# A change to a kernel

A Trainium2 kernel in raw Bass for eight cores. Each change is traced through the code before it is run; then its result is given, and at the end why.

## The inputs

From the reference program:

~~~python
kernel_name = 'mk_audio_tower_d1_tok_audfeat512_r4_d1e34b'
~~~

The reference program's inputs, by name, type and shape, before any split over the cores:

~~~text
x: float32 [32, 256, 23]
L0_tok_W: float32 [128, 115]
L0_tok_b: float32 [128]
L0_tok_gamma: float32 [128]
L0_tok_beta: float32 [128]
L0_attn_W_dq: float32 [128, 64]
L0_attn_W_uq: float32 [64, 128]
L0_attn_W_qr: float32 [64, 16]
L0_attn_W_dkv: float32 [128, 85]
L0_attn_W_ukv: float32 [85, 256]
L0_attn_W_kr: float32 [128, 16]
L0_attn_W_o: float32 [128, 128]
L0_attn_q_ln_g: float32 [64]
L0_attn_q_ln_b: float32 [64]
L0_attn_kv_ln_g: float32 [85]
L0_attn_kv_ln_b: float32 [85]
L0_ffn_gw1: float32 [128, 64]
L0_ffn_gb1: float32 [64]
L0_ffn_gw2: float32 [64, 8]
L0_ffn_gb2: float32 [8]
L0_ffn_we1: float32 [8, 128, 256]
L0_ffn_be1: float32 [8, 256]
L0_ffn_we2: float32 [8, 256, 128]
L0_ffn_be2: float32 [8, 128]
~~~

## The kernel

This version passes the check below. Parts that the changes do not touch are left out, as marked.

~~~python
from contextlib import ExitStack
import numpy as np
import concourse.bass as bass
from concourse import mybir
F32 = mybir.dt.float32
F32R = mybir.dt.float32r
BF16 = mybir.dt.bfloat16
ALU = mybir.AluOpType
ACT = mybir.ActivationFunctionType
AX = mybir.AxisListType
CORES = 8
B_ALL, T_IN, D_IN = 32, 256, 23
B = B_ALL // CORES
CTX = 5
T = T_IN - (CTX - 1)
# ... lines 16 to 18 left out
D = 128
N_TOK = B * T
CH = 2 * T
N_CH = N_TOK // CH
CONV_CH = B_ALL * T // CH
CT = CH // TILE
HEADS, DH, R = 8, 16, 2
DQ = DH + R
Q_PROJ, KV_PROJ = D // 2, 2 * D // 3
ROT = HEADS * R
EXPERTS, HID = 8, 256
# ... lines 30 to 33 left out
PROJ_W = 3 * D + 4 * ROT
STAT_W = D + Q_PROJ + KV_PROJ + 1
FRAME_PARTS = (1, 1, 2, 3, 3, 3, 3)
RING = 3
# ... lines 38 to 44 stand in the diff
PREPARED = 10
# ... lines 46 to 54 stand in the diff
    views, at = {}, 0
    for name, rows, cols in pack:
        views[name] = tile[0:rows, at:at + cols]
        at += cols
    return views
def wait(eng, sem, value):
    if value > 0:
        eng.wait_ge(sem, value)
def build(nc, A, out):
    ctx = ExitStack()
    with ctx:
        def sb(name, shape, dt=F32, where=ctx):
            return where.enter_context(nc.sbuf_tensor(name, shape, dt))
        def sem(name):
            return ctx.enter_context(nc.semaphore(name))
        h = sb("h", [D, N_TOK])
        pack = sb("pack", [128, width(PACK)])
        ffn_pack = sb("ffn_pack", [128, width(FFN_PACK)])
        token_pack = sb("token_pack", [TILE, width(TOKEN_PACK)])
        conv_in = sb("conv_in", [128, D + 3])
# ... lines 75 to 81 stand in the diff
        w1_hi = sb("w1_hi", [D, EXPERTS * HID], F32R)
        w1_lo = sb("w1_lo", [D, EXPERTS * HID], F32R)
        w2_hi = sb("w2_hi", [D, EXPERTS * HID], F32R)
        w2_lo = sb("w2_lo", [D, EXPERTS * HID], F32R)
# ... lines 86 to 109 left out
        rt = [sb(f"rt{i}", [TILE, CT, EXPERTS]) for i in range(6)]
        rs = sb("rs", [TILE, 6, CT])
        cat = sb("cat", [TILE, CT, 2 * EXPERTS], F32R)
        comb_t = [sb(f"comb_t{c}", [2 * EXPERTS, CH], F32R) for c in range(N_CH)]
# ... lines 114 to 121 stand in the diff
        stack = [sb(f"stack{i}", [128, 2, 4, T], F32R) for i in range(2)]
# ... lines 123 to 138 stand in the diff
        with ExitStack() as conv_mem:
            def cb(name, shape, dt=F32):
                return sb(name, shape, dt, conv_mem)
            frames = cb("frames", [K_PAD, B_ALL * T])
            relu_own = cb("relu_own", [D, N_TOK])
            relu_other = [cb(f"relu_other{i}", [D, CH]) for i in range(RING)]
# ... lines 145 to 155 left out
        o_feat = sb("o_feat", [D, T])
        with ExitStack() as square_mem:
            squares = sb("squares", [TILE, 2 * B, STAT_W], where=square_mem)
        stack.append(sb("stack2", [128, 2, 4, T], F32R))
# ... lines 160 to 166 stand in the diff
        eye_bf, mask = masks[:, 0, :], masks[:, 1:5, :]
        ps = ctx.enter_context(nc.psum_tensor("ps", [128, 8, 512], F32))
        def bank(k, rows, cols, at=0):
            return ps[0:rows, k, at:at + cols]
        def spread_bank(n):
            return BC if n < EXPERTS else BC + n % 2
        TR = 0
# ... lines 174 to 194 stand in the diff
            return relu_own[:, c * CH:c * CH + CH] if c < N_CH else relu_other[c % RING][:, :]
        def group_tiles(g):
            return slice(2 * GROUPS[g][0], 2 * GROUPS[g][1])
        def group(x, g):
            return x[:, GROUPS[g][0] * T:GROUPS[g][1] * T]
        def chunk(x, c):
            return x[:, c * CH:c * CH + CH]
        block = ctx.enter_context(nc.Block())
        @block.sync
        def _(sp):
            at = 0
            for n, s_part_in in zip(FRAME_PARTS, s_frames):
                cols = slice(at * CH, (at + n) * CH)
                sp.dma_start(frames[:, cols], A["frames"][:, cols]).then_inc(s_part_in, 16)
                at += n
            sp.dma_start(pick_raw[:, :, :], A["pick"]).then_inc(s_pick, 16)
            sp.dma_start(token_pack[:, :], A["token_pack"]).then_inc(s_token, 16)
            sp.dma_start(masks[:, :, :], A["masks"]).then_inc(s_masks, 16)
            sp.dma_start(w1_raw[:, :], A["we1"]).then_inc(s_raw1, 16)
            sp.dma_start(w2_raw[:, :], A["we2"]).then_inc(s_raw2, 16)
            sp.dma_start(ffn_pack[:, :], A["ffn_pack"]).then_inc(s_ffn_in, 16)
            for b in range(B):
                p = b % 2
                sp.wait_ge(s_mt_out, b + 1)
                for half in range(2):
                    row = SLOT * half + STACK
                    sp.dma_start(stack[b % 3][row:row + 1, 0, :, :].bitcast(F32),
                                 neg_max_t[p][4 * half:4 * half + 4, :].bitcast(F32)).then_inc(s_m_dma[p], 16)
            for c in range(N_CH):
# ... lines 224 to 230 stand in the diff
        @block.gpsimd
        def _(pool):
            pool.memset(held[:, :], 0.0)
            pool.memset(cell[:, 0:1], 0.0).then_inc(s_cell, 1)
            pool.memset(cell[:, 1:2], 1.0).then_inc(s_cell, 1)
# ... lines 236 to 240 left out
            pool.wait_ge(s_cell, 2)
            pool.wait_ge(s_pool_c, 3)
            for b in range(2):
                for side in range(2):
                    fill = cell[:, side:side + 1].rearrange("p (a b c) -> p a b c", a=1, b=1)
                    pool.tensor_copy(slots[b][:, :, side, :, STACK:],
                                     fill.to_broadcast([TILE, 2, HEADS, SLOT - STACK])).then_inc(s_pool_c, 1)
# ... lines 248 to 269 left out
            def split_weights(k):
# ... lines 271 to 275 left out
                cols = slice(k % W_PIECES * n, k % W_PIECES * n + n)
                pool.tensor_copy(hi[:, cols], raw[:, cols]).then_inc(s_wsplit, 1)
                pool.wait_ge(s_wsplit, 2 * k + 1)
                pool.tensor_tensor(lo[:, cols], raw[:, cols], hi[:, cols].bitcast(F32), ALU.subtract)\
                    .then_inc(s_wsplit, 1)
            def rotate(b):
# ... lines 282 to 284 left out
                pool.tensor_tensor(ra, ra, trig, ALU.mult).then_inc(s_pool, 1)
                pool.wait_ge(s_pool, b + 1)
                rr = rope[q][:, :, :, :, :].rearrange("p t s a (h r) -> p (t s) a h r", r=R)
                pool.tensor_tensor(x_tok[q][:, :, :, :, DH:].rearrange("p t s h r -> p (t s) h r"),
                                   rr[:, :, 0], rr[:, :, 1], ALU.add).then_inc(s_rope, 1)
            def causal(b, parts):
                p = b % 2
                for k in parts:
                    units, t = ((2, p1[p][:, :, :, :]), (4, p0[p][:, 0:2, :, 0:TILE]), (6, p0[p][:, 2:4, :, 0:TILE]))[k]
                    wait(pool, s_masked, 3 * b + k)
# ... lines 295 to 317 left out
            rotate(1)
            for k in range(8, 11):
                split_weights(k)
            pool.wait_ge(s_ffn_in, 16)
# ... lines 322 to 327 stand in the diff
                if i >= 2:
                    causal(i - 2, (2,))
                split_weights(9 + 2 * i)
                if i + 1 < B:
                    split_weights(10 + 2 * i)
                causal(i - 1, (0, 1))
# ... lines 334 to 357 stand in the diff
            act.dma_start(conv_in[:, :], A["conv_in"]).then_inc(s_conv_in, 16)
            act.dma_start(pack[:, :], A["pack"]).then_inc(s_pack, 16)
            act.wait_ge(s_cell, 2)
            act.activation(warm[:, 0:1], cell[:, 1:2], ACT.Sqrt)
            act.wait_ge(s_conv_in, 16)
            for c in range(CONV_CH):
# ... lines 364 to 366 left out
                act.activation(relu_out(c), bank(c % 4, D, CH), ACT.Relu, bias=conv_bias).then_inc(s_relu, 1)
# ... lines 368 to 375 left out
            act.activation(stat_hi[:, :], bank(4, D, STAT_W), ACT.Identity).then_inc(s_fold_hi, 1)
            act.wait_ge(s_fold, 3)
            act.activation(proj_hi[:, :], bank(5, D, PROJ_W), ACT.Identity).then_inc(s_fold_hi, 1)
# ... lines 379 to 381 left out
            for g in range(len(GROUPS)):
                act.activation(group(hs_hi, g), group(relu_own, g), ACT.Identity, scale=vecs[:, 8:9],
                               bias=vecs[:, 9:10]).then_inc(s_hs_hi, 1)
# ... lines 385 to 392 left out
            def slots_high(b):
# ... lines 394 to 396 left out
                wait(act, s_tr, 4 * (b - 1))
                if b == 0:
                    act.wait_ge(s_pool_c, 3 + 4 + B)
# ... lines 400 to 416 left out
            def exp(b, u):
                half, k = u % 2, u // 2
# ... lines 419 to 424 left out
            def values_out(b):
                act.wait_ge(s_pv, b + 1)
                wait(act, s_ot, b)
                act.activation(o_sb[:, :, :], bank(M0, D, 2 * T).rearrange("p (a b) -> p a b", a=2), ACT.Identity)\
                    .then_inc(s_o_out, 1)
            def feat_out(b):
                act.wait_ge(s_nt, b + 1)
                wait(act, s_wo, b)
                act.activation(o_feat[:, :], bank(M1, D, T), ACT.Identity).then_inc(s_nt_out, 1)
            def gate_square(c):
                act.wait_ge(s_cen, c + 1)
                act.activation(sq2[:, :, :], bank(G[c], TILE, 4 * D).rearrange("p (a b) -> p a b", a=4), ACT.Square,
                               scale=float(D ** -0.5)).then_inc(s_sq2, 1)
            def gate_high(c):
                act.wait_ge(s_xt, c + 1)
                act.activation(chunk(xh, c), bank(G[c], D, CH), ACT.Identity).then_inc(s_xh, 1)
            def gate_relu(c):
                act.wait_ge(s_gate, c + 1)
                wait(act, s_logit, c)
                act.activation(gh[0:64, :], bank(G[c], 64, CH), ACT.Relu, bias=gb1).then_inc(s_gh, 1)
            def router_exp(c):
                act.wait_ge(s_router, R_END * c + R_EXP)
                act.activation(rt[0][:, :, :], rt[1][:, :, :], ACT.Exp).then_inc(s_rexp, 1)
            def router_tanh(c):
                act.wait_ge(s_router, R_END * c + R_DIFF)
                act.activation(rs[:, 4, :], rs[:, 3, :], ACT.Tanh, scale=0.5).then_inc(s_rexp, 1)
            def combine_out(c):
                act.wait_ge(s_ct, c + 1)
                act.activation(comb_t[c][:, :], bank(G[c], 2 * EXPERTS, CH), ACT.Identity).then_inc(s_ct_out, 1)
# ... lines 454 to 506 left out
            def gelu(n):
                e, p = n % EXPERTS, n % 3
                wait(act, s_low0, n - 2)
                wait(act, s_low1, n - 2)
                for half in range(2):
# ... lines 512 to 545 stand in the diff
            count = {}
            def link(ins, s=s_prep):
                count[s] = count.get(s, 0) + 1
                ins.then_inc(s, 1)
# ... lines 550 to 556 left out
            V.tensor_reduce(vecs[:, 11:12], wdq, AX.X, ALU.add).then_inc(s_rowsum, 1)
            V.tensor_reduce(vecs[:, 13:14], wdkv[:, 0:KV_PROJ], AX.X, ALU.add).then_inc(s_rowsum, 1)
            for c in range(CONV_CH):
                dve.wait_ge(s_relu, c + 1)
                V.bn_stats(bn[:, c, :], relu_out(c)).then_inc(s_bn, 1)
                if c == FOLD + 1:
                    dve.wait_ge(s_fold, 1)
                    V.tensor_copy(yq_t[:, :], bank(6, Q_PROJ, D)).then_inc(s_fold_lo, 1)
                    V.tensor_copy(yk_t[:, :], bank(6, KV_PROJ, D, D)).then_inc(s_fold_lo, 1)
# ... lines 566 to 571 left out
            V.tensor_scalar(v, var, EPS, None, ALU.add).then_inc(s_bn, 1)
            V.tensor_scalar(neg, mean, -1.0, None, ALU.mult).then_inc(s_prep, 1)
# ... lines 574 to 579 left out
            V.tensor_tensor(gr, r, gamma, ALU.mult).then_inc(s_prep, 1)
# ... lines 581 to 584 left out
            V.scalar_tensor_tensor(vecs[:, 9:10], vecs[:, 8:9], neg, beta, op0=ALU.mult, op1=ALU.add).then_inc(s_bn, 1)
# ... lines 586 to 646 left out
            def neg_maximum(b, u):
                half, k = u % 2, u // 2
# ... lines 649 to 653 left out
                V.tensor_reduce(dst, src, AX.X, ALU.max, negate=True).then_inc(s_max, 1)
            def normalise(b):
                dve.wait_ge(s_ot, b + 1)
                wait(dve, s_nt, b)
                o = bank(M1, TILE, 512).rearrange("p (a c) -> p a c", c=32)
                V.reciprocal(o_rec[:, :, :], o[:, :, DH:DH + 1]).then_inc(s_rec, 1)
                dve.wait_ge(s_rec, b + 1)
                V.tensor_tensor(o_tok[:, :, :].rearrange("p t (a d) -> p (t a) d", d=DH), o[:, :, 0:DH],
                                o_rec[:, :, :].to_broadcast([TILE, 16, DH]), ALU.mult).then_inc(s_o_norm, 1)
            def residual(b):
                dve.wait_ge(s_wo, b + 1)
                hb = h[:, b * T:(b + 1) * T]
                V.scalar_tensor_tensor(hb, bank(M0, D, T), o_bias[:, :], hb, op0=ALU.add, op1=ALU.add)\
                    .then_inc(s_resid, 1)
            def gate_var(c):
                dve.wait_ge(s_sq2, c + 1)
                V.tensor_reduce(st2[:, 0, :], sq2[:, :, :], AX.X, ALU.add).then_inc(s_chain2, 1)
                dve.wait_ge(s_chain2, 4 * c + 1)
                V.tensor_scalar(st2[:, 3, :], st2[:, 0, :], EPS, None, ALU.add).then_inc(s_var2, 1)
            def gate_rstd(c):
                r, w, v = (st2[:, k, :] for k in (1, 2, 3))
                dve.wait_ge(s_pow, c + 1)
                V.tensor_tensor(w, r, r, ALU.mult).then_inc(s_chain2, 1)
                dve.wait_ge(s_chain2, 4 * c + 2)
                V.scalar_tensor_tensor(w, w, -0.5, v, op0=ALU.mult, op1=ALU.mult).then_inc(s_chain2, 1)
                dve.wait_ge(s_chain2, 4 * c + 3)
                V.scalar_tensor_tensor(r, w, 1.5, r, op0=ALU.add, op1=ALU.mult).then_inc(s_chain2, 1)
            def gate_norm(c):
                dve.wait_ge(s_chain2, 4 * c + 4)
                wait(dve, s_xt, c)
                V.tensor_tensor(xn[:, :, :], bank(G[c], TILE, 4 * D).rearrange("p (a b) -> p a b", a=4),
                                st2[:, 1, :].rearrange("p (a b) -> p a b", b=1).to_broadcast([TILE, CT, D]),
                                ALU.mult).then_inc(s_xn, 1)
# ... lines 687 to 690 left out
            def router(c, ops):
                shape = [TILE, CT, EXPERTS]
                logits = bank(G[c], TILE, CT * EXPERTS).rearrange("p (t e) -> p t e", e=EXPERTS)
                t = [x[:, :, :] for x in rt]
                r = [rs[:, k, :] for k in range(6)]
                ranks = rank.rearrange("p (a e) -> p a e", a=1).to_broadcast(shape)
# ... lines 697 to 704 stand in the diff
                        return V.tensor_tensor(sel, sel, ranks, ALU.mult)
                    if k == 3:
                        return V.tensor_reduce(tmp, sel, AX.X, ALU.max)
                    return V.tensor_tensor(sel, sel, over(tmp), ALU.is_equal)
                for k in ops:
                    if k == 0:
                        dve.wait_ge(s_logit, c + 1)
                        op = V.tensor_reduce(r[0], logits, AX.X, ALU.max)
                    else:
                        dve.wait_ge(s_router, R_END * c + k)
                    if k == 1:
# ... lines 716 to 735 stand in the diff
                        op = V.tensor_scalar(r[2], r[4], 0.5, 0.5, ALU.mult, ALU.add)
                    elif k == 19:
                        op = V.tensor_tensor(t[0], t[3], over(r[1]), ALU.mult)
                    elif k == 20:
                        op = V.tensor_tensor(t[1], t[5], over(r[2]), ALU.mult)
                    elif k == 21:
                        op = V.tensor_tensor(t[2], t[0], t[1], ALU.add)
                    elif k == 22:
                        wait(dve, s_ct, c)
# ... lines 745 to 793 left out
            residual(B - 3)
            gate_var(0)
            gate_rstd(0)
            gate_norm(0)
            gate_low(0)
# ... lines 799 to 867 stand in the diff
            def three(dst, w_hi, w_lo, x_hi, x_lo, first=True, last=True):
                mm(dst, w_hi, x_hi, start=first, stop=False)
                mm(dst, w_hi, x_lo, start=False, stop=False)
                return mm(dst, w_lo, x_hi, start=False, stop=last)
            def fold():
# ... lines 873 to 886 left out
                mm(bank(7, D, 1, 300), wk_raw[:, D:], kv_gb[:, 1:2], start=True, stop=True).then_inc(s_fold, 1)
# ... lines 888 to 894 left out
            for c in range(CONV_CH):
                if c in first_of:
                    pe.wait_ge(first_of[c], 16)
                wait(pe, s_relu, c - 3)
                mm(bank(c % 4, D, CH), conv_w, chunk(frames, c), start=True, stop=True).then_inc(s_conv, 1)
                if c == FOLD:
                    pe.wait_ge(s_prepared, PREPARED)
                    mm(bank(6, Q_PROJ, D), wdq, centre, start=True, stop=True)
                    mm(bank(6, KV_PROJ, D, D), wdkv[:, 0:KV_PROJ], centre, start=True, stop=True).then_inc(s_fold, 1)
            fold()
            keep_warm(WARM[5], M0)
            def stat(g):
# ... lines 907 to 909 left out
                for j in range(tiles.start, tiles.stop):
                    t = slice(j * TILE, (j + 1) * TILE)
                    last = three(bank(j, TILE, STAT_W), hs_hi[:, t], hs_lo[:, t], stat_hi[:, :], stat_lo[:, :])
                last.then_inc(s_stat, 1)
            def project(b):
# ... lines 915 to 920 left out
                for t in range(2):
                    tt = slice(b * T + t * TILE, b * T + (t + 1) * TILE)
                    last = three(bank(Y[b] + t, TILE, PROJ_W), hs_hi[:, tt], hs_lo[:, tt], proj_hi[:, :], proj_lo[:, :])
                last.then_inc(s_proj, 1)
            def to_stack(b, k):
# ... lines 926 to 931 left out
                for t in range(2):
                    wait(pe, (s_tr_act, s_tr_dve)[t], 2 * b + k)
                    for j in range(4):
                        src = slots[b % 2][:, t, 1 - k, 2 * j:2 * j + 2, :].rearrange("p h d -> p (h d)")
                        last = mm(bank(TR + t, D, TILE, j * TILE), src, eye_r[:, :], start=True, stop=True)
                    last.then_inc(s_tr, 1)
            def score(b, u):
                half, k, st = u % 2, u // 2, stack[b % 3]
# ... lines 940 to 961 left out
            def score_t(b, u):
                half, k, st = u % 2, u // 2, stack[b % 3]
# ... lines 964 to 970 left out
                if k == 0:
                    dst = bank(P + half, TILE, 4 * TILE).rearrange("p (a b) -> p a b", a=4)
                    for j in range(4):
                        last = mm(dst[:, j], st[rows, 1, j, TILE:], st[rows, 0, j, TILE:], start=True, stop=True)
                else:
                    dst = bank(P + half, TILE, 2 * T).rearrange("p (a b) -> p a b", a=2)
                    for j in range(2):
                        m = 2 * k - 2 + j
                        last = mm(dst[:, j], st[rows, 1, m, 0:TILE], st[rows, 0, m, :], start=True, stop=True)
                last.then_inc(s_st, 1)
            def max_t(b):
                pe.wait_ge(s_max, 6 * b + 6)
                for t in range(2):
                    last = nc.tensor.transpose(bank(S, HEADS, TILE, t * TILE),
# ... lines 985 to 987 left out
            def values(b):
# ... lines 989 to 996 left out
                for g in range(2):
# ... lines 998 to 1000 left out
                    for j in range(4):
                        last = mm(o[32 * j:32 * j + 32, g, TILE:], v_ones[b][:, 1, 4 * g + j, :],
                                  p1[q][:, j, g, :], start=False, stop=True, skip_group_check=True)
                last.then_inc(s_pv, 1)
            def values_t(b):
# ... lines 1006 to 1008 left out
                for t in range(2):
                    for g in range(2):
                        last = nc.tensor.transpose(bank(M1, TILE, D, (2 * t + g) * D),
                                                   o_sb[:, g, t * TILE:t * TILE + TILE], eye)
                last.then_inc(s_ot, 1)
            def normed_t(b):
                pe.wait_ge(s_o_norm, b + 1)
                for t in range(2):
                    last = nc.tensor.transpose(bank(M1, D, TILE, t * TILE), o_tok[:, t, :], eye[0:TILE, 0:TILE])
                last.then_inc(s_nt, 1)
            def output(b):
                pe.wait_ge(s_nt_out, b + 1)
                mm(bank(M0, D, T), wo_t, o_feat[:, :], start=True, stop=True).then_inc(s_wo, 1)
            def gate_centre(c):
                pe.wait_ge(s_resid, 2 * c + 2)
                if c == 0:
                    pe.wait_ge(s_tr_act, 2 * B)
                    pe.wait_ge(s_tr_dve, 2 * B)
                for j in range(CT):
                    t = slice(c * CH + j * TILE, c * CH + (j + 1) * TILE)
                    last = mm(bank(G[c], TILE, D, j * D), h[:, t], centre, start=True, stop=True)
                last.then_inc(s_cen, 1)
            def gate_t(c):
                pe.wait_ge(s_xn, c + 1)
                for j in range(CT):
                    last = nc.tensor.transpose(bank(G[c], D, TILE, j * TILE), xn[:, j, :], eye[0:TILE, 0:TILE])
                last.then_inc(s_xt, 1)
            def gate(c):
                pe.wait_ge(s_xl, c + 1)
                if c == 0:
                    pe.wait_ge(s_gsplit, 2)
                three(bank(G[c], 64, CH), gw1_hi[:, :], gw1_lo[:, :], chunk(xh, c), chunk(xl, c)).then_inc(s_gate, 1)
            def logits(c):
                pe.wait_ge(s_gh, c + 1)
                for j in range(CT):
                    last = mm(bank(G[c], TILE, EXPERTS, EXPERTS * j), gh[:, j * TILE:j * TILE + TILE], gw2,
                              start=True, stop=True)
                last.then_inc(s_logit, 1)
            def combine_t(c):
                pe.wait_ge(s_router, R_END * (c + 1))
                for j in range(CT):
                    last = mm(bank(G[c], 2 * EXPERTS, TILE, j * TILE), cat[:, j, :], eye_r[:, :], start=True, stop=True)
                last.then_inc(s_ct, 1)
            def up(n):
                c, e = divmod(n, EXPERTS)
                if n < 2:
                    pe.wait_ge(*((s_mt_out, B), (s_exp, 6 * B))[n])
                    pe.wait_ge(s_wsplit, 4 * W_PIECES)
                for half in range(2):
                    wait(pe, s_gelu, 2 * (n - 2) + half + 1)
                    cols = slice(e * HID + half * D, e * HID + half * D + D)
                    three(bank(UP + 2 * (n % 2) + half, D, CH), w1_hi[:, cols], w1_lo[:, cols],
                          chunk(xh, c), chunk(xl, c)).then_inc(s_up, 1)
            def spread(n):
                c, e = divmod(n, EXPERTS)
# ... lines 1064 to 1081 stand in the diff
            project(0)
            keep_warm(WARM[0], M1)
            stat(1)
            pe.wait_ge(s_v, 1)
# ... lines 1086 to 1092 left out
            for i in range(B - 1):
# ... lines 1094 to 1130 left out
                if i == 0:
                    pe.wait_ge(s_fold_lo, 7)
                    mm(bank(M0, D, 1, 300), wo_t, v_bias[:, :], start=True, stop=True).then_inc(s_fold, 1)
# ... lines 1134 to 1153 left out
            pe.wait_ge(s_mt_out, B)
# ... lines 1155 to 1165 left out
            up(0)
            output(z - 1)
            up(1)
            values(z)
# ... lines 1170 to 1198 stand in the diff
    return np.concatenate([np.pad(arrays[n], ((0, rows - arrays[n].shape[0]), (0, cols - arrays[n].shape[1])))
                           for n, _, cols in pack], 1)
def kernel(**inputs):
# ... lines 1202 to 1210 left out
    one_of = np.eye(EXPERTS, dtype=np.float32)
    common = {
        "conv_in": np.concatenate([np.pad(a["L0_tok_W"].T, ((0, D - K_IN), (0, 0))),
                                   np.stack([a["L0_tok_b"], a["L0_tok_gamma"], a["L0_tok_beta"]], 1)], 1),
        "pack": packed(PACK, {
            "wdq": t["W_dq"], "wdkv": t["W_dkv"], "wkr": t["W_kr"],
            "wo_t": t["W_o"].T.reshape(4, 2, DH, D).transpose(1, 0, 2, 3).reshape(D, D),
            "eye": np.eye(128, dtype=np.float32), "centre": (np.eye(D) - 1.0 / D).astype(np.float32),
            "wq_raw": np.concatenate([t["W_uq"], t["W_qr"]], 1),
            "wk_raw": np.concatenate([t["W_ukv"][:, :D], t["W_ukv"][:, D:].reshape(KV_PROJ, 4, 2, DH)
# ... lines 1221 to 1233 stand in the diff
    common = {f"in_{n}_dram": np.ascontiguousarray(v) for n, v in common.items()}
    frames = np.concatenate([a["x"][:, i:i + T].transpose(2, 0, 1) for i in range(CTX)]
                            + [np.zeros((K_PAD - K_IN, B_ALL, T), np.float32)], 0)
    per_core = []
    for core in range(CORES):
# ... lines 1239 to 1247 left out
~~~

## The check

Each version is built for the chip and then run in the instruction-level simulator with its race detector on. The run must end, and the outputs must be finite and agree with the reference within bounds. A version can fail by a data race, a semaphore race, a deadlock, NaN or inf, wrong values, a read of memory that it has not written, or a refusal by the build. The simulator fills memory that was never written with NaN and refuses most reads of bytes that still belong to an earlier tile.

## Change 1, to the kernel above

~~~diff
--- before.py
+++ after.py
@@ -38,7 +38,7 @@
 FOLD = 10
 W_PIECES = 8
 UNITS = N_CH * EXPERTS
-LAG = 3
+LAG = 4
 GROUPS = ((0, 1), (1, B))
 WARM = (8, 5, 8, 3, 8, 11, 6, 8, 8, 4)
 BUSY = {"slots": 1, "stack": 0, "maxima": 2, "masked": 0, "values": 1, "row": 3}
@@ -46,9 +46,9 @@
 PACK = (("wdq", D, Q_PROJ), ("wdkv", D, KV_PROJ + 1), ("wkr", D, 2 * ROT), ("wo_t", D, D), ("eye", 128, 128),
         ("centre", D, D), ("wq_raw", Q_PROJ, D + 2 * ROT), ("wk_raw", KV_PROJ, 2 * D), ("q_gb", Q_PROJ, 2),
         ("kv_gb", KV_PROJ, 2))
-FFN_PACK = (("be1", D, 2 * EXPERTS), ("be2", D, EXPERTS), ("gw1", D, 64), ("gb1", 64, 1), ("gw2", 65, EXPERTS))
+FFN_PACK = (("be1", D, 2 * EXPERTS), ("gw1", D, 64), ("gb1", 64, 1), ("gw2", 65, EXPERTS))
 TOKEN_PACK = (("trig", TILE, 2 * 4 * ROT), ("rank", TILE, EXPERTS))
-R_EXP, R_DIFF, R_END = 2, 17, 24
+R_EXP, R_DIFF, R_END = 2, 13, 24
 def width(pack):
     return sum(cols for _, _, cols in pack)
 def columns(tile, pack):
@@ -75,7 +75,8 @@
         masks = sb("masks", [TILE, 5, TILE], BF16)
         bkv_wide = sb("bkv_wide", [KV_PROJ, TILE])
         idle = sb("idle", [128, 512], BF16)
-        pick = sb("pick", [2 * EXPERTS, EXPERTS, D], F32R)
+        pick = sb("pick", [2 * EXPERTS, EXPERTS + 1, D], F32R)
+        be2_lo = sb("be2_lo", [2 * EXPERTS, D], F32R)
         vecs = sb("vecs", [D, 16])
         bn = sb("bn", [D, CONV_CH, 6])
         bn_mv = sb("bn_mv", [D, 2])
@@ -114,8 +115,6 @@
         st2 = sb("st2", [TILE, 4, CT])
         xn = sb("xn", [TILE, CT, D])
         gh = sb("gh", [65, CH])
-        part = [sb(f"part{i}", [D, CH]) for i in range(2)]
-        comb = [sb(f"comb{i}", [D, CH]) for i in range(2)]
         total = [sb(f"total{i}", [D, CH]) for i in range(N_CH)]
         x_tok = [sb(f"x_tok{i}", [TILE, 2, 2, HEADS, DQ]) for i in range(2)]
         rope = [sb(f"rope{i}", [TILE, 2, 2, 2, ROT]) for i in range(2)]
@@ -123,16 +122,16 @@
         neg_max = [sb(f"neg_max{i}", [TILE, 2, 2, 4]) for i in range(2)]
         neg_max_t = [sb(f"neg_max_t{i}", [HEADS, T], F32R) for i in range(2)]
         sq2 = sb("sq2", [TILE, CT, D])
+        wk_g = sb("wk_g", [KV_PROJ, 2 * D])
         with ExitStack() as raw_mem:
             w1_raw = sb("w1_raw", [D, EXPERTS * HID], where=raw_mem)
             w2_raw = sb("w2_raw", [D, EXPERTS * HID], where=raw_mem)
-            pick_raw = sb("pick_raw", [2 * EXPERTS, EXPERTS, D], where=raw_mem)
+            pick_raw = sb("pick_raw", [2 * EXPERTS, EXPERTS + 1, D], where=raw_mem)
             ones = sb("ones", [128, TILE], where=raw_mem)
             bq_wide = sb("bq_wide", [Q_PROJ, TILE], where=raw_mem)
             yq_t = sb("yq_t", [Q_PROJ, D], where=raw_mem)
             yk_t = sb("yk_t", [KV_PROJ, D], where=raw_mem)
             wq_g = sb("wq_g", [Q_PROJ, D + 2 * ROT], where=raw_mem)
-            wk_g = sb("wk_g", [KV_PROJ, 2 * D], where=raw_mem)
         act_f = [sb(f"act_f{i}", [D, 2, CH]) for i in range(2)]
         act_hi = [sb(f"act_hi{i}", [D, 2, CH], F32R) for i in range(2)]
         act_lo = [sb(f"act_lo{i}", [D, 2, CH], F32R) for i in range(2)]
@@ -160,7 +159,7 @@
         W, F, K = columns(pack, PACK), columns(ffn_pack, FFN_PACK), columns(token_pack, TOKEN_PACK)
         wdq, wdkv, wkr, wo_t, eye, centre = (W[n] for n in ("wdq", "wdkv", "wkr", "wo_t", "eye", "centre"))
         wq_raw, wk_raw, q_gb, kv_gb = (W[n] for n in ("wq_raw", "wk_raw", "q_gb", "kv_gb"))
-        be1, be2, gw1, gb1, gw2 = (F[n] for n in ("be1", "be2", "gw1", "gb1", "gw2"))
+        be1, gw1, gb1, gw2 = (F[n] for n in ("be1", "gw1", "gb1", "gw2"))
         trig, rank = K["trig"], K["rank"]
         conv_w = conv_in[0:K_PAD, 0:D]
         conv_bias, gamma, beta = (conv_in[:, D + k:D + k + 1] for k in range(3))
@@ -174,21 +173,22 @@
         Y = (0, 4, 0, 0)
         S, P, M0, M1 = 2, 4, 6, 7
         G = (0, 1)
-        BC, UP, DOWN = 0, 2, 6
+        BC, UP = 0, 2
+        DOWN = (7, 6)
         (s_conv_in, s_pack, s_token, s_masks, s_ffn_in, s_pick, s_raw1, s_raw2, s_pool_c, s_idle, s_rowsum, s_wide, s_prepared, s_prep, s_fold, s_fold_hi,
          s_fold_lo, s_conv, s_relu, s_bn, s_normed, s_normed1, s_hs_hi, s_hs_lo, s_hs_lo1, s_stat, s_square, s_proj,
          s_scaled, s_x, s_pool, s_rope, s_slot_hi, s_slot_lo, s_tr, s_tr_act, s_tr_dve, s_score, s_max, s_mt, s_mt_out,
          s_m_dma0, s_m_dma1, s_st, s_exp, s_masked, s_v, s_pv, s_o_out, s_ot, s_rec, s_o_norm, s_nt, s_nt_out, s_wo,
          s_resid, s_cen, s_sq2, s_chain2, s_var2, s_pow, s_root, s_varis, s_xn, s_xt, s_xh, s_xl, s_gate, s_gh, s_logit, s_router, s_rexp,
-         s_ct, s_ct_out, s_bc, s_bc_out, s_up, s_gelu, s_high0, s_high1, s_low0, s_low1, s_down, s_part, s_total, s_out0, s_out1, s_wsplit,
-         s_gsplit, s_picked, s_cell) = (sem(n) for n in (
+         s_ct, s_ct_out, s_bc, s_up, s_gelu, s_high0, s_high1, s_low0, s_low1, s_down, s_weighed, s_total, s_out0, s_out1, s_wsplit,
+         s_gsplit, s_picked, s_be2, s_cell) = (sem(n) for n in (
             "s_conv_in s_pack s_token s_masks s_ffn_in s_pick s_raw1 s_raw2 s_pool_c s_idle s_rowsum s_wide s_prepared s_prep s_fold s_fold_hi "
             "s_fold_lo s_conv s_relu s_bn s_normed s_normed1 s_hs_hi s_hs_lo s_hs_lo1 s_stat s_square s_proj "
             "s_scaled s_x s_pool s_rope s_slot_hi s_slot_lo s_tr s_tr_act s_tr_dve s_score s_max s_mt s_mt_out "
             "s_m_dma0 s_m_dma1 s_st s_exp s_masked s_v s_pv s_o_out s_ot s_rec s_o_norm s_nt s_nt_out s_wo "
             "s_resid s_cen s_sq2 s_chain2 s_var2 s_pow s_root s_varis s_xn s_xt s_xh s_xl s_gate s_gh s_logit s_router s_rexp "
-            "s_ct s_ct_out s_bc s_bc_out s_up s_gelu s_high0 s_high1 s_low0 s_low1 s_down s_part s_total s_out0 s_out1 s_wsplit "
-            "s_gsplit s_picked s_cell").split())
+            "s_ct s_ct_out s_bc s_up s_gelu s_high0 s_high1 s_low0 s_low1 s_down s_weighed s_total s_out0 s_out1 s_wsplit "
+            "s_gsplit s_picked s_be2 s_cell").split())
         s_frames = [sem(f"s_frames{k}") for k in range(len(FRAME_PARTS))]
         s_m_dma, s_out = (s_m_dma0, s_m_dma1), (s_out0, s_out1)
         def relu_out(c):
@@ -224,7 +224,7 @@
                 halves = 1 + c // (N_CH - 1)
                 for k in range(halves):
                     cols = slice(k * CH // halves, (k + 1) * CH // halves)
-                    sp.wait_ge(s_total, EXPERTS * (c + 1) + k)
+                    sp.wait_ge(s_total, 1 + c + k)
                     sp.dma_start(chunk(out, c)[:, cols], total[c][:, cols]).then_inc(s_out[c], 16)
             for c in range(N_CH):
                 sp.wait_ge(s_out[c], 16 * (1 + c // (N_CH - 1)))
@@ -322,6 +322,9 @@
             pool.tensor_copy(gw1_hi[:, :], gw1).then_inc(s_gsplit, 1)
             pool.wait_ge(s_gsplit, 1)
             pool.tensor_tensor(gw1_lo[:, :], gw1, gw1_hi[:, :].bitcast(F32), ALU.subtract).then_inc(s_gsplit, 1)
+            pool.wait_ge(s_picked, 1)
+            pool.tensor_tensor(be2_lo[:, :], pick_raw[:, EXPERTS, :], pick[:, EXPERTS, :].bitcast(F32), ALU.subtract)\
+                .then_inc(s_be2, 1)
             for i in range(1, B):
                 if i + 1 < B:
                     rotate(i + 1)
@@ -334,24 +337,14 @@
             gate_power(0)
             causal(B - 2, (2,))
             causal(B - 1, (0, 1, 2))
-            def add(n):
-                c, e = divmod(n, EXPERTS)
-                pool.wait_ge(s_part, n + 1)
-                if e:
-                    pool.wait_ge(s_total, n)
-                acc = total[c][:, :] if e else chunk(h, c)
-                pool.tensor_tensor(total[c][:, :], acc, part[n % 2][:, :], ALU.add).then_inc(s_total, 1)
             def low(n):
                 p = n % 3
                 pool.wait_ge(s_high0, n + 1)
                 pool.tensor_tensor(act_lo[p][:, 0, :], act_f[p][:, 0, :], act_hi[p][:, 0, :].bitcast(F32),
                                    ALU.subtract).then_inc(s_low0, 1)
-            for n in range(UNITS + LAG - 1):
-                if n > LAG:
-                    add(n - LAG - 1)
-                if n < UNITS:
-                    low(n)
-                if n == 3:
+            for n in range(UNITS):
+                low(n)
+                if n == 1:
                     gate_power(1)
         @block.scalar
         def _(act):
@@ -512,34 +505,37 @@
                     act.wait_ge(s_up, 2 * n + half + 1)
                     act.activation(act_f[p][:, half, :], bank(UP + 2 * (n % 2) + half, D, CH), ACT.Gelu,
                                    bias=be1[:, 2 * e + half:2 * e + half + 1]).then_inc(s_gelu, 1)
-            def spread_out(n):
-                act.wait_ge(s_bc, n + 1)
-                wait(act, s_part, n - 1)
-                act.activation(comb[n % 2][:, :], bank(spread_bank(n), D, CH), ACT.Identity).then_inc(s_bc_out, 1)
-            for n in range(UNITS + LAG + 1):
-                if n > LAG:
-                    spread_out(n - LAG - 1)
-                if n == 2:
-                    router_tanh(0)
-                if n < UNITS:
-                    gelu(n)
-                if n == 1:
-                    values_out(z)
-                if n == 2:
-                    feat_out(z)
+            def high(n):
+                p = n % 3
+                act.wait_ge(s_weighed, n + 1)
+                wait(act, s_down, n - 2)
+                for half in range(2):
+                    act.activation(act_hi[p][:, half, :], act_f[p][:, half, :], ACT.Identity)\
+                        .then_inc((s_high0, s_high1)[half], 1)
+            gelu(0)
+            gelu(1)
+            values_out(z)
+            router_tanh(0)
+            gelu(2)
+            combine_out(0)
+            feat_out(z)
+            high(0)
+            high(1)
+            gate_square(1)
+            for n in range(3, UNITS):
+                gelu(n)
+                if n == 8:
+                    combine_out(1)
+                high(n - 1)
                 if n == 3:
-                    combine_out(0)
-                    gate_square(1)
+                    gate_high(1)
+                if n == 4:
+                    gate_relu(1)
                 if n == 5:
-                    gate_high(1)
-                if n == 6:
-                    gate_relu(1)
+                    router_exp(1)
                 if n == 7:
-                    router_exp(1)
-                if n == 9:
                     router_tanh(1)
-                if n == EXPERTS + LAG:
-                    combine_out(1)
+            high(UNITS - 1)
         @block.vector
         def _(dve):
             V = nc.vector
@@ -697,8 +693,6 @@
                 def over(v):
                     return v.rearrange("p (t a) -> p t a", a=1).to_broadcast(shape)
                 def first_largest(k, v, top, sel, tmp):
-                    if k == 0:
-                        return V.tensor_reduce(top, v, AX.X, ALU.max)
                     if k == 1:
                         return V.tensor_tensor(sel, v, over(top), ALU.is_equal)
                     if k == 2:
@@ -716,20 +710,24 @@
                         op = V.tensor_tensor(t[1], logits, over(r[0]), ALU.subtract)
                     elif k == R_EXP:
                         dve.wait_ge(s_rexp, 2 * c + 1)
-                        op = V.tensor_reduce(r[1], t[0], AX.X, ALU.add)
+                        op = V.tensor_reduce(r[0], t[0], AX.X, ALU.max)
                     elif k == 3:
-                        op = V.reciprocal(r[2], r[1])
-                    elif k == 4:
-                        op = V.tensor_tensor(t[2], t[0], over(r[2]), ALU.mult)
-                    elif 5 <= k < 10:
-                        op = first_largest(k - 5, t[2], r[0], t[3], r[1])
+                        op = V.tensor_reduce(r[2], t[0], AX.X, ALU.add)
+                    elif 4 <= k < 8:
+                        op = first_largest(k - 3, t[0], r[0], t[3], r[1])
+                    elif k == 8:
+                        op = V.scalar_tensor_tensor(t[4], t[3], -2.0, t[0], op0=ALU.mult, op1=ALU.add)
+                    elif k == 9:
+                        op = V.reciprocal(r[5], r[2])
                     elif k == 10:
-                        op = V.scalar_tensor_tensor(t[4], t[3], -2.0, t[2], op0=ALU.mult, op1=ALU.add)
-                    elif 11 <= k < 16:
-                        op = first_largest(k - 11, t[4], r[2], t[5], r[1])
-                    elif k == 16:
+                        op = V.tensor_reduce(r[2], t[4], AX.X, ALU.max)
+                    elif k == 11:
                         op = V.tensor_tensor(r[3], r[2], r[0], ALU.subtract)
-                    elif k == R_DIFF:
+                    elif k == R_DIFF - 1:
+                        op = V.tensor_tensor(r[3], r[3], r[5], ALU.mult)
+                    elif R_DIFF <= k < R_DIFF + 4:
+                        op = first_largest(k - R_DIFF + 1, t[4], r[2], t[5], r[1])
+                    elif k == 17:
                         dve.wait_ge(s_rexp, 2 * c + 2)
                         op = V.tensor_scalar(r[1], r[4], -0.5, 0.5, ALU.mult, ALU.add)
                     elif k == 18:
@@ -799,69 +797,47 @@
             normalise(B - 2)
             router(0, range(R_EXP))
             residual(B - 2)
-            router(0, range(R_EXP, 5))
-            def high(n, half):
+            def weigh(n):
                 p = n % 3
-                if half == 0:
-                    wait(dve, s_down, n - 2)
-                dve.wait_ge(s_gelu, 2 * n + half + 1)
-                V.tensor_copy(act_hi[p][:, half, :], act_f[p][:, half, :]).then_inc((s_high0, s_high1)[half], 1)
+                dve.wait_ge(s_gelu, 2 * n + 2)
+                dve.wait_ge(s_bc, n + 1)
+                share = bank(spread_bank(n), D, CH).rearrange("p (a b) -> p a b", a=1).to_broadcast([D, 2, CH])
+                V.tensor_tensor(act_f[p][:, :, :], act_f[p][:, :, :], share, ALU.mult).then_inc(s_weighed, 1)
             def low(n):
                 p = n % 3
                 dve.wait_ge(s_high1, n + 1)
                 V.tensor_tensor(act_lo[p][:, 1, :], act_f[p][:, 1, :], act_hi[p][:, 1, :].bitcast(F32),
                                 ALU.subtract).then_inc(s_low1, 1)
-            def weigh(n):
-                e = n % EXPERTS
-                dve.wait_ge(s_down, n + 1)
-                dve.wait_ge(s_bc_out, n + 1)
-                wait(dve, s_total, n - 1)
-                V.scalar_tensor_tensor(part[n % 2][:, :], bank(DOWN + (n + 1) % 2, D, CH), be2[:, e:e + 1], comb[n % 2][:, :],
-                                       op0=ALU.add, op1=ALU.mult).then_inc(s_part, 1)
-            def add_share(n):
-                c, halves = n // EXPERTS, 1 + (n == UNITS - 1)
-                dve.wait_ge(s_part, n + 1)
-                dve.wait_ge(s_total, n)
+            def finish(c):
+                halves = 1 + c // (N_CH - 1)
+                dve.wait_ge(s_resid, B)
+                dve.wait_ge(s_down, EXPERTS * (c + 1))
                 for k in range(halves):
                     cols = slice(k * CH // halves, (k + 1) * CH // halves)
-                    V.tensor_tensor(total[c][:, cols], total[c][:, cols], part[n % 2][:, cols], ALU.add)\
+                    V.tensor_tensor(total[c][:, cols], bank(DOWN[c], D, CH)[:, cols], chunk(h, c)[:, cols], ALU.add)\
                         .then_inc(s_total, 1)
-            finish = {(0, 1): (5, 6, 7), (0, 2): (8, 9, 10), (0, 3): (11, 12, 13), (1, 1): (14, 15, 16),
-                      (2, 1): (17, 18), (2, 2): (19, 20), (2, 3): (21, 22, 23)}
-            route = {(6, 3): (0, 1), (7, 0): (2,), (7, 1): (3, 4), (7, 2): (5, 6), (7, 3): (7,), (8, 0): (8,),
-                     (8, 1): (9, 10), (8, 2): (11, 12), (8, 3): (13,), (9, 0): (14, 15, 16), (9, 2): (17, 18),
-                     (9, 3): (19, 20), (10, 0): (21, 22), (10, 1): (23,)}
-            for n in range(UNITS + LAG + 1):
-                if LAG < n != UNITS:
-                    weigh(n - LAG - 1)
-                if n >= UNITS + LAG - 1:
-                    add_share(n - LAG - 1)
-                router(1, route.get((n, 0), ()))
-                if n < UNITS:
-                    high(n, 0)
-                router(0, finish.get((n, 1), ()))
-                router(1, route.get((n, 1), ()))
-                if n < UNITS:
-                    high(n, 1)
-                if n == UNITS - 1:
-                    weigh(n - LAG)
+            router(0, range(R_EXP, R_END))
+            normalise(z)
+            weigh(0)
+            weigh(1)
+            residual(z)
+            low(0)
+            gate_var(1)
+            weigh(2)
+            gate_rstd(1)
+            low(1)
+            gate_norm(1)
+            route = {4: range(R_EXP), 5: range(R_EXP, 10), 6: range(10, 17), 7: range(17, R_END)}
+            for n in range(3, UNITS):
+                weigh(n)
+                low(n - 1)
                 if n == 3:
-                    gate_var(1)
-                if n == 4:
-                    gate_rstd(1)
-                    gate_norm(1)
-                if n == 5:
                     gate_low(1)
-                router(0, finish.get((n, 2), ()))
-                router(1, route.get((n, 2), ()))
-                if n < UNITS:
-                    low(n)
-                if n == 1:
-                    normalise(z)
-                if n == 2:
-                    residual(z)
-                router(0, finish.get((n, 3), ()))
-                router(1, route.get((n, 3), ()))
+                router(1, route.get(n, ()))
+                if n == EXPERTS + 3:
+                    finish(0)
+            low(UNITS - 1)
+            finish(1)
         @block.tensor
         def _(pe):
             mm = nc.tensor.matmul
@@ -1064,18 +1040,22 @@
                 pe.wait_ge(s_ct_out, c + 1)
                 if n == 0:
                     pe.wait_ge(s_picked, 1)
-                wait(pe, s_bc_out, n if n <= EXPERTS else n - 1)
+                wait(pe, s_weighed, n if n <= EXPERTS else n - 1)
                 mm(bank(spread_bank(n), D, CH), pick[:, e, :], comb_t[c][:, :], start=True, stop=True).then_inc(s_bc, 1)
+            def bias(c):
+                pe.wait_ge(s_be2, 1)
+                pe.wait_ge(s_ct_out, c + 1)
+                pe.wait_ge(*((s_nt_out, B), (s_resid, B))[c])
+                mm(bank(DOWN[c], D, CH), pick[:, EXPERTS, :], comb_t[c][:, :], start=True, stop=False)
+                mm(bank(DOWN[c], D, CH), be2_lo[:, :], comb_t[c][:, :], start=False, stop=False)
             def down(n):
-                e = n % EXPERTS
-                wait(pe, s_part, n - 1)
-                if n < 2:
-                    pe.wait_ge(*((s_nt_out, B), (s_resid, B))[n])
+                c, e = divmod(n, EXPERTS)
                 for half in range(2):
                     pe.wait_ge((s_low0, s_low1)[half], n + 1)
                     cols = slice(e * HID + half * D, e * HID + half * D + D)
-                    last = three(bank(DOWN + (n + 1) % 2, D, CH), w2_hi[:, cols], w2_lo[:, cols],
-                                 act_hi[n % 3][:, half, :], act_lo[n % 3][:, half, :], half == 0, half == 1)
+                    last = three(bank(DOWN[c], D, CH), w2_hi[:, cols], w2_lo[:, cols],
+                                 act_hi[n % 3][:, half, :], act_lo[n % 3][:, half, :],
+                                 False, e == EXPERTS - 1 and half == 1)
                 last.then_inc(s_down, 1)
             pe.wait_ge(s_relu, CONV_CH)
             stat(0)
@@ -1170,29 +1150,30 @@
             up(2)
             values_t(z)
             up(3)
+            combine_t(0)
+            spread(0)
             normed_t(z)
-            for n in range(LAG, UNITS + LAG):
-                if n == 8:
+            spread(1)
+            output(z)
+            spread(2)
+            for n in range(UNITS):
+                if n + LAG < UNITS:
+                    up(n + LAG)
+                if n == 0:
+                    gate_centre(1)
+                if n == 1:
+                    gate_t(1)
+                if n == 2:
+                    gate(1)
+                if n == 5:
+                    combine_t(1)
+                if n % EXPERTS == 0:
+                    bias(n // EXPERTS)
+                down(n)
+                if n + 3 < UNITS:
+                    spread(n + 3)
+                if n == 2:
                     logits(1)
-                if LAG < n < UNITS:
-                    up(n)
-                if n == 4:
-                    combine_t(0)
-                    gate_centre(1)
-                    spread(0)
-                if n == 6:
-                    gate_t(1)
-                if n == 7:
-                    gate(1)
-                if n - LAG > EXPERTS:
-                    spread(n - LAG)
-                down(n - LAG)
-                if n == LAG:
-                    output(z)
-                if n == EXPERTS + LAG:
-                    combine_t(1)
-                if 0 < n - LAG <= EXPERTS:
-                    spread(n - LAG)
 def packed(pack, arrays):
     rows = max(r for _, r, _ in pack)
     rows = 128 if rows > TILE else rows
@@ -1221,13 +1202,15 @@
                                       .transpose(0, 2, 1, 3).reshape(KV_PROJ, D)], 1),
             "q_gb": np.stack([t["q_ln_g"], t["q_ln_b"]], 1), "kv_gb": np.stack([t["kv_ln_g"], t["kv_ln_b"]], 1)}),
         "ffn_pack": packed(FFN_PACK, {
-            "be1": f["be1"].reshape(EXPERTS, 2, D).transpose(2, 0, 1).reshape(D, 2 * EXPERTS), "be2": f["be2"].T,
+            "be1": f["be1"].reshape(EXPERTS, 2, D).transpose(2, 0, 1).reshape(D, 2 * EXPERTS),
             "gw1": f["gw1"], "gb1": f["gb1"][:, None], "gw2": np.concatenate([f["gw2"], f["gb2"][None]], 0)}),
         "token_pack": packed(TOKEN_PACK, {
             "trig": np.concatenate([cos, sin, cos, sin], 2).reshape(TILE, 2 * 4 * ROT).astype(np.float32),
             "rank": np.broadcast_to(np.arange(EXPERTS, 0, -1), (TILE, EXPERTS)).astype(np.float32)}),
         "masks": np.stack([np.eye(TILE)] + [tri] * 4, 1).astype(ml_dtypes.bfloat16),
-        "pick": np.broadcast_to(np.concatenate([one_of, one_of], 0)[:, :, None], (2 * EXPERTS, EXPERTS, D)),
+        "pick": np.concatenate([np.broadcast_to(np.concatenate([one_of, one_of], 0)[:, :, None],
+                                                (2 * EXPERTS, EXPERTS, D)),
+                                np.concatenate([f["be2"], f["be2"]], 0)[:, None, :]], 1),
         "we1": f["we1"].transpose(1, 0, 2).reshape(D, EXPERTS * HID),
         "we2": f["we2"].reshape(EXPERTS, 2, D, D).transpose(2, 0, 1, 3).reshape(D, EXPERTS * HID),
     }
~~~

### Trace

1. Hunks in order.
   - LAG goes 3→4. `be2` leaves FFN_PACK. R_DIFF goes 17→13.
   - `pick` and `pick_raw` get a ninth slab, and `be2_lo` [16,128] F32R is new. `part` and `comb` are removed, and `wk_g` leaves `raw_mem`.
   - DOWN becomes banks (7, 6). The semaphores `s_bc_out` and `s_part` go; `s_weighed` and `s_be2` arrive.
   - SP waits on `s_total` at 1+c+k.
   - Pool gains the `be2_lo` subtraction, loses `add`, and runs `gate_power(1)` at n=1.
   - ACT takes over `high`, and its order is rewritten.
   - DVE: router ops are renumbered, `weigh` multiplies `act_f` in place, and `finish` is new.
   - PE: `bias(c)` is new, `down` accumulates over eight experts, and the loop is reordered.
   - Host: `pick` carries be2 twice.

2. Names. Both semaphore lists end `s_bc s_up ... s_down s_weighed s_total ... s_gsplit s_picked s_be2 s_cell`, so names and strings pair up. No printed line still uses `part`, `comb`, `be2`, `s_part` or `s_bc_out`.

3. Does the raw region still fit under the act buffers? `act_f`, `act_hi` and `act_lo` (two each) are 6×4032 = 24192 B. Raw now holds w1 8192, w2 8192, pick_raw 9·128·4 = 4608, ones 504, bq_wide 504, yq_t 512, yk_t 512 and wq_g 640, which is 23664 (23680 with 32-byte rounding). That is below 24192, so `frames`, which follows, is not overlapped. With `wk_g` kept inside it would have spilled; it was moved. Total space falls: four 2016 B buffers go, about 2 KB is added.

4. Who may overwrite pick_raw before its readers finish? It spans bytes 16384–20992, over `act_lo[0]` and the head of `act_lo[1]`. `low(0)` waits `s_high0`, hence `s_weighed` 1, `s_bc` 1 and `s_picked`. The new read of slab 8 (20480–20992) is on Pool, and the overwriter of those bytes is Pool's own `low(1)`, half 0 (20160–22176), much later in the queue. The Trainium skill's GPSIMD page says each core serves its own 16 partitions of every instruction in turn; rows 0–15 belong to core 0 in both. The read precedes the write, and Pool's own waits on `s_wsplit` in the `split_weights` calls between the two, on copies issued after the read, cover it.

5. `be2_lo` inputs: `pool.wait_ge(s_picked, 1)` covers the pick copy, whose line is left out, so its slice and position cannot be verified. Both operands are SBUF, 16 partitions. `bias` waits `s_be2`. All matmul operands are F32R with K=16.

6. Router, hand run for c=0.
   - k=2: r0 = max of t0. k=1 had already read the old r0, and `s_router` ≥ 2 guards it. k=3: r2 = sum.
   - k=4..7: `first_largest` 1..4 on t0 into t3, tmp r1. k=8: t4 = t0−2·t3; the winner becomes 1−2 = −1 and the others stay nonnegative.
   - k=9: r5 = 1/r2. k=10: r2 = max t4, after k=9 has read r2. k=11, 12: r3 = (r2−r0)·r5.
   - `router_tanh` waits for 13, meaning ops 0..12 are done, so r3 is final.
   - k=13..16: steps 1..4 on t4 into t5. k=17: waits `s_rexp` 2, rewrites r1 after k=16 read it. Then 18..23 as before.
   Twenty-four ops match R_END, and the probability difference equals the old one.

7. Is `weigh` legal and correct? In0 is SBUF, in1 is one PSUM bank with a zero-step dim, and the output is fp32 SBUF. Only one tensor comes from PSUM, as the PSUM page demands. Since down is linear, Σ W2(c·gelu) + be2·c equals the old sum. comb_t rows hold hi then lo, and be2 is repeated in rows 8–15, so both contribute. `pick[:, e]` fills all 128 output partitions with the share.

8. Accumulation bits. `bias` issues `start=True` on bank 7 (c=0) or 6 (c=1), and then 48 down matmuls with start False follow. Does anything else start in that bank meanwhile? After bias(0), PE uses banks 0, 1 and 2–5; `normed_t(z)` and `output(z)` come before the loop. bias(0) waits `s_nt_out` B (the last ACT read of bank 7); bias(1) waits `s_resid` B (the last DVE read of bank 6). No clear intrudes.

9. Bank 0/1 shares. spread(1) waits `s_weighed` 1, and so on up to spread(8) at 8, all in bank 0. spread(9) takes bank 1 and waits 8; combine_out(1) has read that bank, by `s_ct_out` 2. spread(10) takes bank 0 and waits 9. spread(15) waits 14, meaning weigh(13) is done. Each bank is free.

10. Slot reuse. gelu(3) rewrites act_f[0] after `s_low0`, `s_low1` ≥ 1; low(0) follows weigh(0) and high(0). high(3) waits `s_down` 1, which frees act_hi[0], and low(3) inherits this through high. At the end high(15) waits `s_down` 13, freeing slot 0.

11. Deadlock, start. PE runs up(2), values_t, up(3), combine_t(0). up(3) needs gelu(1). combine_t(0) needs router op 23, which needs tanh(0); ACT reaches tanh after values_out(z), fed by values(z), already issued. gelu(2) needs up(2). combine_out(0) then releases spread(0). DVE: router(0), normalise(z) (values_t issued), weigh(0). spread(1) follows. feat_out(z) feeds output(z), and residual(z) waits on that, after weigh(1), which needs only spread(1).

12. n=0: up(4) needs gelu(2), issued before feat_out. gate_centre(1) needs residual(z), then gate_square(1), gate_var(1) and weigh(2) (spread(2) issued). gate_rstd(1) needs Pool's power, after Pool low(1), fed by high(1), which precedes gate_square on ACT. down(0) needs DVE low(0), before gate_var. spread(3) needs weigh(2). No cycle.

13. n=1..2: up(5) needs gelu(3), which needs low(0). gate_t(1) needs gate_norm(1). On ACT, high(2) precedes gate_high(1); DVE gate_low(1) follows weigh(3) and low(2). gate(1) at PE n=2, then down(2), and spread(5) needs weigh(4), which stands before router(1, 0..1) on DVE. logits(1) then needs gate_relu(1), after high(3). Open chain.

14. Router 1: exp(1) at ACT n=5 follows high(4), with weigh(5) needing gelu(5) and spread(5). tanh(1) at n=7 needs op 12, done in DVE n=6. combine_t(1) at PE n=5 needs DVE n=7: weigh(7) needs spread(7) from PE n=4, and up(7) from n=3. combine_out(1) after gelu(8) needs up(8), from PE n=4. spread(8) follows. up(8) reads chunk 1 of xh and xl, after gate(1) waited `s_xl`.

15. Output. finish(0) at n=11 waits `s_down` 8; down(7) needs nothing later on DVE. finish(1) waits 16. `s_total` becomes 1, then 2, 3; SP waits 1, then 2, 3. `s_resid` B orders h. All halves are stored.

16. Weighing. Every printed count, bank and slot closes. The riskiest access is Pool's read of pick_raw slab 8 in memory later owned by act_lo[1], closed by Pool's own waits on `s_wsplit` between that read and `low(1)`; the 23664 B sum keeps the raw region off `frames`. The residual doubt is the unseen pick copy. Forecast: the version should pass.

Verdict before the run: it passes the check (chance of passing: 84 in 100).

### Result

The version passed the check.

## Why change 1 passed

A near version failed with a data race:

~~~text
RaceCondition: Single-core race (core 0)
WRITE(wk_g) without proper synchronization with prior op READ(frames) which is PE instruction #7, but this WRITE is only synchronized with PE instructions through #0.
Prior Instruction I-1153 :  PE Matmult wait:S[s_frames0]>=16 out=[dt.float32@ps_set:[[4096, 128], [1, 504]]] in=[dt.float32@frames_set:[[8064, 120], [1, 504]], dt.float32@conv_in_set:[[131, 120], [1, 128]]] start_tensor_calc=True stop_tensor_calc=True tile_size=(128, 128) tile_position=(0, 0)  update:S[s_conv]++1
[cut]
~~~

From that version to this one:

~~~diff
--- before.py
+++ after.py
@@ -123,4 +123,5 @@
         neg_max_t = [sb(f"neg_max_t{i}", [HEADS, T], F32R) for i in range(2)]
         sq2 = sb("sq2", [TILE, CT, D])
+        wk_g = sb("wk_g", [KV_PROJ, 2 * D])
         with ExitStack() as raw_mem:
             w1_raw = sb("w1_raw", [D, EXPERTS * HID], where=raw_mem)
@@ -132,5 +133,4 @@
             yk_t = sb("yk_t", [KV_PROJ, D], where=raw_mem)
             wq_g = sb("wq_g", [Q_PROJ, D + 2 * ROT], where=raw_mem)
-            wk_g = sb("wk_g", [KV_PROJ, 2 * D], where=raw_mem)
         act_f = [sb(f"act_f{i}", [D, 2, CH]) for i in range(2)]
         act_hi = [sb(f"act_hi{i}", [D, 2, CH], F32R) for i in range(2)]
~~~

The easiest place to break was the space shared by the raw buffers and the later act buffers. `pick_raw` grows to `EXPERTS + 1` slabs, from 4096 to 4608 B per partition. Without `wk_g`, the `raw_mem` buffers sum to 16384 + 4608 + 1008 + 1024 + 640 = 23664 B. The six act buffers declared right after take 6 × 4032 = 24192 B, and `frames` is the next printed allocation. The old set with `wk_g` came to 24176 B and just fitted.

The near version kept `wk_g` (1024 B) as the last raw buffer, giving 24688 B. Its tail therefore ran 496 B (512 B if each 504 B buffer is rounded up to 512) into the start of `frames`. That matches the message: a WRITE of `wk_g` against a READ of `frames` by the PE conv matmul I-1153, which reads the first 504 columns. The write was ordered with PE only through #0, while the read is #7.

Moving `wk_g = sb("wk_g", [KV_PROJ, 2 * D])` ahead of `with ExitStack() as raw_mem` gives it its own bytes. The rule comes from the code's allocation scopes and the message: two names on the same bytes need an order between their accesses.

The new accumulation in one bank also holds: `bias` alone starts it, and every `down` matmul passes start False.

The trace in hindsight. Step 3 decided it: it summed the raw region to 23664 B against 24192 B and said that `wk_g` kept inside would have spilled, which the near run bears out. Step 5 rested on the left-out pick copy; the pass settles for the simulator that slab 8 is written and ordered before `be2_lo` and `bias` use it. The order of Pool's slab 8 read before `low(1)`, with Pool's waits on `s_wsplit` between the two, also stood in that run. On a chip this is not run.

To carry over. When a buffer grows inside a scope whose bytes are reused by later allocations, sum that scope against what is laid over it and name the buffer that comes next, since an overlap of a few hundred bytes there makes two unordered names share memory.
